# A change to a kernel

A Trainium2 kernel in raw Bass. Each change is traced through the code before it is run; then its result is given, and at the end why.

## The inputs

The reference program's inputs, by name, type and shape:

~~~text
x: float32 [8, 1024, 64]
adj: float32 [1024, 1024]
L0_gnn_H: float32 [1024, 64]
L0_gnn_W: float32 [64, 64]
L0_gnn_W_ind: float32 [64, 64]
L0_gnn_a_node: float32 [64]
L0_gnn_a_gn: float32 [64]
L0_gnn_a_ge: float32 [64]
L0_gnn_fcW: float32 [64, 128]
L0_gnn_fcb: float32 [128]
L0_gnn_av: float32 [128]
L1_gnn_node_embeddings: float32 [1024, 16]
L1_gnn_Wq: float32 [64, 64]
L1_gnn_bq: float32 [64]
L1_gnn_Wk: float32 [64, 64]
L1_gnn_bk: float32 [64]
L1_gnn_Wv: float32 [64, 64]
L2_gnn_embedding: float32 [1024, 16]
L2_gnn_weight: float32 [16, 3, 64, 64]
L2_gnn_bias: float32 [16, 64]
L3_gnn_net_params: float32 [8192]
~~~

## The kernel

This version passes the check below. Parts that the changes do not touch are left out, as marked.

~~~python
from contextlib import ExitStack
import concourse.bass as bass
from concourse import mybir
F32 = mybir.dt.float32
F32R = mybir.dt.float32r
BF16 = mybir.dt.bfloat16
I32 = mybir.dt.int32
ALU = mybir.AluOpType
ACT = mybir.ActivationFunctionType
AX = mybir.AxisListType
P = 128
B = 8
N = 1024
F = 64
E = 64
NT = N // P
BP = B // 2
BF = B * F
HALF = N // 2
D = 16
CHUNKS = 3
ROUND = CHUNKS * P
ROUNDS = -(-P * E // ROUND)
NEG = -1e9
BIG = 3e38
OUT = -1e30
EPS = 1e-5
C_ID = 0
C_ID2 = C_ID + P
C_ONE = C_ID2 + P
C_BEFORE = C_ONE + P
C_TRI = C_BEFORE + P
C_STEP = C_TRI + NT + 1
C_IOTA = C_STEP + ROUNDS + 1
C_PJ = C_IOTA + ROUND
C_M1 = C_PJ + CHUNKS * (ROUNDS + 1)
C_NEGH = C_M1 + 1
CW = C_NEGH + 2 * NT
W_H = 0
# ... lines 40 to 46 stand in the diff
W_GE = W_AV + 1
W_Q = W_GE + F
W_K = W_Q + P
W_V = W_K + P
W_BQ = W_V + P
W_BK = W_BQ + 1
W_EMB = W_BK + 1
W_L3 = W_EMB + NT * D
WW = W_L3 + 2 * P
def program(nc, x_nat, x_tr, adj_tr, h_nat, h_tr, consts, weights, w01, w2, emb_bias, out):
    ctx = ExitStack()
    with ctx:
        def sb(name, shape, dt=F32):
            return ctx.enter_context(nc.sbuf_tensor(name, shape, dt))
        stage_sems = []
        def sem(name):
            stage_sems.append(nc.alloc_semaphore(name))
            return stage_sems[-1]
# ... lines 65 to 68 left out
        PS = ctx.enter_context(nc.psum_tensor("PS", [P, 8, 512], F32))
        ADJH = sb("ADJH", [P, NT, N], F32R)
        ADJL = sb("ADJL", [P, NT, N], F32R)
        CN = sb("CN", [P, CW])
        WT = sb("WT", [P, WW])
        SLOT = NT * BF
        SLOTS_IN_ARENA = 7
        arena_at = -(-nc.sbuf_base // 32) * 32
        arena = sb("arena", [P, SLOTS_IN_ARENA * SLOT])
        def rounded(name, column, shape):
            n = 1
            for k in shape[1:]:
                n *= k
            assert column + n <= SLOTS_IN_ARENA * SLOT
            return nc.alloc_sbuf_tensor_at(name, shape, F32R, offset=arena_at + 4 * column)
# ... lines 84 to 87 left out
        ident = CN[:, C_ID:C_ID + P]
        ones = CN[:, C_ONE:C_ONE + P]
        def bits(ap):
            return ap.bitcast(F32)
        def wt(at, n, rows=P):
            return WT[0:rows, at:at + n]
        def tile(t):
            return slice(t * P, (t + 1) * P)
        def groups(ap):
            return ap.rearrange("p (b f) -> p b f", f=F)
        def spread(ap, n=F):
            return ap.unsqueeze(2).broadcast_to([ap.shape[0], ap.shape[1], n])
# ... lines 100 to 107 left out
        def link(dve, ins):
            ln_count[0] += 1
            ins.then_inc(ln_step, 1)
            dve.wait_ge(ln_step, ln_count[0])
# ... lines 112 to 115 left out
        def norm_scales(dve, n, at=0, sign=0.5):
# ... lines 117 to 125 left out
            dve.tensor_scalar(v, v, 1.0 / F, EPS, ALU.mult, ALU.add).then_inc(ln_var, 1)
        ln_var = ctx.enter_context(nc.semaphore("ln_var"))
        ln_rstd = ctx.enter_context(nc.semaphore("ln_rstd"))
        def norm_rstd(pool, n, at, nth):
            pool.wait_ge(ln_var, nth)
            pool.tensor_tensor(LN_Y[:, at:at + n], LN_V[:, at:at + n], CN[:, C_NEGH:C_NEGH + n], ALU.pow).then_inc(ln_rstd, 1)
# ... lines 132 to 139 left out
        def adjacent(pe, rest, t, acc, high, low, parts=None):
            for m in range(NT):
                if parts:
                    pe.wait_ge(parts[0], parts[2] + m + 1)
                pe.matmul(acc, ADJH[:, m, tile(t)], high(m), start=(m == 0), stop=False, skip_group_check=True)
            with pe.If(rest > 0):
                for m in range(NT):
                    pe.matmul(acc, ADJL[:, m, tile(t)], high(m), start=False, stop=False, skip_group_check=True)
            for m in range(NT):
                if parts:
                    pe.wait_ge(parts[1], parts[2] + m + 1)
                ins = pe.matmul(acc, ADJH[:, m, tile(t)], low(m), start=False, stop=(m == NT - 1), skip_group_check=True)
            return ins
        XN = node_major(5)
        XT = feature_major(0)
        HP = node_major(2)
        XWH = rounded("XWH", 5 * SLOT, [P, NT, BF])
        XWL = rounded("XWL", 6 * SLOT, [P, NT, BF])
        IND = node_major(3)
        RAW = arena[:, 3 * SLOT:4 * SLOT].rearrange("p (r n) -> p r n", n=N)
# ... lines 160 to 172 stand in the diff
                    for i in range(2))
        hN = arena[:, 4 * SLOT + 3 * N:4 * SLOT + 3 * N + NT * E].rearrange("p (t e) -> p t e", e=E)
        limN = arena[:, 4 * SLOT + 3 * N + NT * E:5 * SLOT].rearrange("p (t e) -> p t e", e=E)
        degH = sb("degH", [P, NT])
        none = sb("none", [P, NT])
        degE = sb("degE", [P, NT])
        degS = sb("degS", [P, NT])
        LO = sb("LO", [P, NT])
        HI = sb("HI", [P, NT])
        kst = sb("kst", [NT, ROUNDS])
        kq = sb("kq", [NT, 1])
        first_i = sb("first_i", [1, NT + 1], I32)
        nmx = sb("nmx", [P, BP])
# ... lines 186 to 191 stand in the diff
                            for i in range(4))
        HET = arena[:, edges_at + 4 * edge_cols:edges_at + 5 * edge_cols].rearrange("p (a c) -> p a c", c=P)
        THE = arena[:, edges_at + 5 * edge_cols:edges_at + 7 * edge_cols].rearrange("p (a c) -> p a c", c=P)
        ae = sb("ae", [P, BP])
        SM = sb("SM", [P, 17])
        AGBD = sb("AGBD", [P, B, F])
        DG = arena[:, SLOT:SLOT + B * E].rearrange("p (b e) -> p b e", e=E)
# ... lines 199 to 205 stand in the diff
            sem(s) for s in ("consts_in", "early_in", "weights_in", "x_in", "hT_in", "hN_in", "one_ready"))
        xT_in = [sem(f"xT_in{q}") for q in range(BP)]
        adj_in = [sem(f"adj_in{i}") for i in range(4)]
        adjh_ready, adjl_ready, rest_seen, rest_ready, xwh_ready = (
# ... lines 210 to 219 stand in the diff
        heT_ready, heT_out, fce_ready, the_done, se_ready, sm_ready, seB_ready, seB_out = (
            sem(s) for s in ("heT_ready", "heT_out", "fce_ready", "the_done", "se_ready", "sm_ready", "seB_ready", "seB_out"))
        zero_set, dstep, degT_ready, kq_ready, first_ready, sl = (
            sem(s) for s in ("zero_set", "dstep", "degT_ready", "kq_ready", "first_ready", "sl"))
# ... lines 224 to 231 stand in the diff
                for q in range(BP):
                    sp.dma_start(XT[:, q, :], x_tr[q * P:(q + 1) * P, :]).then_inc(xT_in[q], 16)
                sp.dma_start(hN, h_nat.rearrange("(t p) e -> p t e", p=P)).then_inc(hN_in, 16)
                for t in range(NT):
                    if t >= 4:
                        sp.wait_ge(adjl_ready, t - 3)
                    sp.dma_start(RAW[:, t % 4, :], adj_tr[t * P:(t + 1) * P, :]).then_inc(adj_in[t % 4], 16)
            @block.gpsimd
            def _(pool):
                pool.memset(SM[:, :], 0.0).then_inc(sl, 1)
                pool.memset(AGBD[:, :, :], 0.0).then_inc(zero_set, 1)
                pool.memset(HM[:, :, :], 0.0).then_inc(zero_set, 1)
                pool.memset(zero16[:, :], 0.0).then_inc(zero_set, 1)
                pool.wait_ge(sl, 1)
                pool.memset(SM[0:64, 16:17], 1.0).then_inc(zero_set, 1)
                for t in range(NT):
                    pool.wait_ge(adj_in[t % 4], 16 * (t // 4 + 1))
                    pool.wait_ge(adjh_ready, t + 1)
                    pool.tensor_tensor(ADJL[:, t, :], RAW[:, t % 4, :], bits(ADJH[:, t, :]), ALU.subtract).then_inc(adjl_ready, 1)
            @block.scalar
            def _(act):
                act.dma_start(WT[:, 0:W_EARLY], weights[:, 0:W_EARLY]).then_inc(early_in, 16)
                act.dma_start(maskT, h_tr).then_inc(hT_in, 16)
                act.dma_start(CN[:, :], consts).then_inc(consts_in, 16)
                act.dma_start(WT[:, W_EARLY:WW], weights[:, W_EARLY:WW]).then_inc(weights_in, 16)
                def split_adj(t):
                    act.wait_ge(adj_in[t % 4], 16 * (t // 4 + 1))
                    act.activation(ADJH[:, t, :], RAW[:, t % 4, :], ACT.Copy).then_inc(adjh_ready, 1)
                def h_copy(t):
                    act.wait_ge(h_ready, t + 1)
                    act.activation(HP[:, t, :], PS[:, 2 + t % 2, :], ACT.Copy, bias=1.0).then_inc(h_out, 1)
                def likely_nodes(q):
                    act.wait_ge(ex_max, q + 1)
# ... lines 265 to 318 stand in the diff
                split_adj(7)
# ... lines 320 to 336 stand in the diff
            def _(dve):
                def link(ins):
                    dn[0] += 1
                    ins.then_inc(dstep, 1)
                    dve.wait_ge(dstep, dn[0])
                def rest_seen_in(t):
                    dve.wait_ge(adjl_ready, t + 1)
                    dve.tensor_reduce(rest_max[:, t:t + 1], bits(ADJL[:, t, :]), AX.X, ALU.max,
# ... lines 345 to 412 stand in the diff
                xw_low(1)
# ... lines 414 to 442 stand in the diff
                    ins = dve.tensor_copy(SM[r, B + par:2 * B:2], PS[r, 5, 0:BP])
# ... lines 444 to 506 stand in the diff
                def xw_tile(t):
# ... lines 508 to 576 stand in the diff
                    ins = pe.matmul(PS[:, 5, q:q + 1], THE[:, q, :], wt(W_AV, 1), start=True, stop=True)
# ... lines 578 to 584 stand in the diff
        HPH = rounded("HPH", 0, [P, NT, BF])
        HPL = rounded("HPL", 2 * SLOT, [P, NT, BF])
        S1 = arena[:, 6 * SLOT:6 * SLOT + CHUNKS * BF].rearrange("p (c k) -> p c k", k=BF)
        AGS = rounded("AGS", 6 * SLOT + CHUNKS * BF, [P, BF])
        AGM1 = rounded("AGM1", 6 * SLOT + CHUNKS * BF + BF, [P, BF])
        SELF = rounded("SELF", 6 * SLOT + CHUNKS * BF + 2 * BF, [P, CHUNKS, P])
        SELG = rounded("SELG", 6 * SLOT + CHUNKS * BF + 2 * BF + ROUND, [P, CHUNKS, P])
        NSG = rounded("NSG", 6 * SLOT + CHUNKS * BF + 2 * BF + 2 * ROUND, [P, CHUNKS, P])
        S0 = arena[:, 4 * SLOT:4 * SLOT + CHUNKS * BF].rearrange("p (c k) -> p c k", k=BF)
        NSF = arena[:, 4 * SLOT + CHUNKS * BF:4 * SLOT + CHUNKS * BF + ROUND].rearrange("p (c n) -> p c n", n=P)
        EST = arena[:, 4 * SLOT + CHUNKS * BF + ROUND:4 * SLOT + CHUNKS * BF + 2 * ROUND].rearrange("p (c n) -> p c n", n=P)
        NST = arena[:, 4 * SLOT + 3 * N + BF:4 * SLOT + 3 * N + BF + ROUND].rearrange("p (c n) -> p c n", n=P)
# ... lines 597 to 607 left out
        fold_ready, agh_ready, agl_ready, agn_ready, hph_ready, hpl_ready = (
            sem(s) for s in ("fold_ready", "agh_ready", "agl_ready", "agn_ready", "hph_ready", "hpl_ready"))
        ns_half, ns_ready, r_ready, nt_ready, nst_out, est_ready, sT_ready, self_ready, nsg_ready, selg_ready, small_ready = (
            sem(s) for s in ("ns_half", "ns_ready", "r_ready", "nt_ready", "nst_out", "est_ready", "sT_ready", "self_ready",
                             "nsg_ready", "selg_ready", "small_ready"))
        ts_ready, lg_ready, thh_ready, xc_ready, be_ready, cc_ready, gath_ready, m_ready, z_ready, e_ready, t_ready, w_ready = (
            sem(s) for s in ("ts_ready", "lg_ready", "thh_ready", "xc_ready", "be_ready", "cc_ready", "gath_ready", "m_ready",
                             "z_ready", "e_ready", "t_ready", "w_ready"))
        acc_done, acc_out, rn_ready, g_done = (sem(s) for s in ("acc_done", "acc_out", "rn_ready", "g_done"))
# ... lines 617 to 626 left out
        with nc.Block() as block:
# ... lines 628 to 633 left out
            def _(pe):
# ... lines 635 to 676 left out
                pe.nop().then_inc(acc_done, 1)
                for t in range(NT):
# ... lines 679 to 683 left out
                    with pe.Fori(first[t], first[t + 1]) as j:
# ... lines 685 to 707 left out
                        for c in range(CHUNKS):
                            ins = pe.matmul(PS[:, 7, ZN_AT:ZN_AT + B], NST[:, c, :], CC[:, c, :], start=False, stop=True,
                                            skip_group_check=True)
                        ins.then_inc(acc_done, 1)
            @block.vector
            def _(dve):
# ... lines 714 to 732 left out
                dve.tensor_tensor(AGS[64:128, :], PS[64:128, 7, :], bits(AGS[64:128, :]), ALU.subtract).then_inc(agl_ready, 1)
# ... lines 734 to 739 left out
                for t in range(NT):
                    with dve.Fori(first[t], first[t + 1]) as j:
                        k_next, t_next = next_round(j, t, first)
                        at = t_next * (ROUNDS + 1) + k_next
                        def mix(c, nth):
                            dve.wait_ge(gath_ready, CHUNKS * j + nth)
                            dve.tensor_tensor(groups(S0[:, c, :]), groups(PS[:, bank_of[c], :]), spread(BE[:, c, :]),
                                              ALU.mult).then_inc(m_ready, 1)
                        def shift(c, nth):
                            dve.wait_ge(m_ready, CHUNKS * j + nth)
# ... lines 750 to 963 left out
                def turn(q):
                    if q >= 1:
                        pe.wait_ge(gT_o, q)
                    for t in range(NT):
                        ins = pe.transpose(PS[:, t // 4, (t % 4) * P:(t % 4 + 1) * P], GN[:, t, tile(q)], ident)
                    ins.then_inc(gT_r, 1)
                    if q >= 1:
                        pe.wait_ge(iT_o, q)
                    for t in range(NT):
                        ins = pe.transpose(PS[:, 2 + t // 4, (t % 4) * P:(t % 4 + 1) * P], IND[:, t, tile(q)], ident)
                    ins.then_inc(iT_r, 1)
# ... lines 975 to 1011 left out
        NMX, ZZ, RZ = SMALLS
# ... lines 1013 to 1329 left out
        with nc.Block() as block:
# ... lines 1331 to 1579 left out
            def _(pe):
# ... lines 1581 to 1607 left out
                def turn(t):
                    at = turn_banks.start
                    banks_free(unit(t, 0) - 2 if t else 0)
                    pe.wait_ge(xx_ready, 2 * t + 2)
                    for b in range(B):
                        ins = pe.transpose(PS[:, at + b // 4, tile(b % 4)], XX[:, b, :, :].rearrange("p k f -> p (k f)"), ident)
                    ins.then_inc(kT_ready, 1)
# ... lines 1615 to 1653 left out
                def spread_nodes(u, nodes, halves=range(2)):
# ... lines 1655 to 1657 left out
                    for half in halves:
# ... lines 1659 to 1663 left out
                        if last:
                            with pe.If(rest > 0):
                                for m in range(NT):
                                    pe.matmul(acc[:, half, :], NH[:, m, tile(q)], ADJL[:, m, c], start=False, stop=False,
                                              skip_group_check=True)
                        for m in nodes:
                            if u == 0 and half == 0:
                                pe.wait_ge(n_l, m + 1)
                            ins = pe.matmul(acc[:, half, :], NL[:, m, tile(q)], ADJH[:, m, c], start=False, stop=(m == NT - 1),
                                            skip_group_check=True)
# ... lines 1674 to 1716 left out
def kernel(**inputs):
# ... lines 1718 to 1723 left out
    consts[:, C_ID2:C_ID2 + P] = np.tile(np.eye(F), (2, 2))
# ... lines 1725 to 1729 left out
    consts[:, C_PJ:C_M1] = np.arange(1, ROUND * (ROUNDS + 1) + 1).reshape(CHUNKS * (ROUNDS + 1), P).T
# ... lines 1731 to 1733 left out
    def diagonal(at, w):
        n = w.shape[1]
        weights[0:64, at:at + n] = w
        weights[64:128, at + n:at + 2 * n] = w
    def twice(at, w):
        weights[0:64, at:at + w.shape[1]] = w
        weights[64:128, at:at + w.shape[1]] = w
    diagonal(W_H, a["L0_gnn_W"])
# ... lines 1742 to 1750 stand in the diff
    weights[:, W_AV] = a["L0_gnn_av"]
    weights[:, W_GE:W_GE + F] = a["L0_gnn_a_ge"][None, :]
    diagonal(W_Q, a["L1_gnn_Wq"])
    diagonal(W_K, a["L1_gnn_Wk"])
    diagonal(W_V, a["L1_gnn_Wv"])
    twice(W_BQ, a["L1_gnn_bq"][:, None])
    twice(W_BK, a["L1_gnn_bk"][:, None])
    weights[:, W_EMB:W_EMB + NT * D] = a["L2_gnn_embedding"].reshape(NT, P, D).transpose(1, 0, 2).reshape(P, NT * D)
    l3 = a["L3_gnn_net_params"].reshape(2, F, F)
    diagonal(W_L3, l3[0])
    diagonal(W_L3 + P, l3[1])
# ... lines 1762 to 1780 left out
~~~

## The check

Each version is built for the chip and then run in the instruction-level simulator with its race detector on. The run must end, and the outputs must be finite and agree with the reference within bounds. A version can fail by a data race, a semaphore race, a deadlock, NaN or inf, wrong values, a read of memory that it has not written, or a refusal by the build. The simulator fills memory that was never written with NaN and refuses most reads of bytes that still belong to an earlier tile. The race detector takes semaphore waits and drains, with what follows from them, as order. Queue order serves between TensorE's matmuls and transposes, except in the row-tile case below; on another engine it does not order a compute instruction's write after an earlier compute instruction's read, whatever the distance. It also counts as data races, when nothing orders them, two engines on one PSUM bank and 32-partition quadrant, reads included; two matmuls from different row tiles of one tiling mode into one bank and quadrant; and two Pool instructions in which different Q7 cores both read or both write the same 16 partitions, the cores being counted from each operand's start partition. A wait on an engine's compute instruction covers its earlier compute instructions. Most reads of SBUF or PSUM bytes last written under another tensor's name are refused, padding included.

## Change 1, to the kernel above

~~~diff
--- before.py
+++ after.py
@@ -40,7 +40,7 @@
 W_IND = W_H + P
 W_HT = W_IND + P
 W_A16 = W_HT + P
-W_EARLY = W_A16 + 2 * B * BP
+W_EARLY = W_A16 + F * BP
 W_FC = W_EARLY
 W_FCB = W_FC + 2 * P
 W_AV = W_FCB + 1
@@ -160,13 +160,12 @@
         EX = feature_major(1)
         ET = arena[:, 6 * SLOT:7 * SLOT].rearrange("p (t q c) -> p t q c", t=NT, q=BP)
         ROWS = 2 * B
-        SC = arena[0:ROWS, 5 * SLOT:5 * SLOT + N]
-        LK = arena[0:ROWS, 5 * SLOT + N:5 * SLOT + 2 * N]
-        PICK = arena[0:ROWS, 5 * SLOT + 2 * N:5 * SLOT + 2 * N + BF]
-        maskT = arena[0:E, 4 * SLOT:4 * SLOT + N]
-        OUTB = nc.alloc_sbuf_tensor_at("OUTB", [E, N], BF16, offset=arena_at + 4 * (4 * SLOT + N))
-        IDB = nc.alloc_sbuf_tensor_at("IDB", [E, P], BF16, offset=arena_at + 4 * (4 * SLOT + N + HALF))
-        WS = arena[:, 4 * SLOT + N + HALF + F:4 * SLOT + N + HALF + F + BP * ROWS].rearrange("p (q c) -> p q c", c=ROWS)
+        SC = arena[0:F, 5 * SLOT:5 * SLOT + N]
+        LK = arena[0:F, 5 * SLOT + N:5 * SLOT + 2 * N]
+        maskT = arena[64:128, 4 * SLOT:4 * SLOT + N]
+        TERMS = rounded("TERMS", 4 * SLOT + N, [P, N])
+        PICK = rounded("PICK", 5 * SLOT + 2 * N, [P, BF])
+        WS = arena[:, 5 * SLOT + 2 * N + BF:5 * SLOT + 2 * N + BF + BP * F].rearrange("p (q c) -> p q c", c=F)
         eff = arena[:, 4 * SLOT + 2 * N:4 * SLOT + 2 * N + NT * E]
         P1 = arena[:, 4 * SLOT + 2 * N + NT * E:4 * SLOT + 3 * N].rearrange("p (t e) -> p t e", e=E)
         LOT, HIT = (arena[:, 4 * SLOT + 3 * N + i * NT * (ROUNDS + 1):4 * SLOT + 3 * N + (i + 1) * NT * (ROUNDS + 1)]
@@ -186,6 +185,7 @@
         Zs = sb("Zs", [P, BP])
         rZ = sb("rZ", [P, BP])
         rdg = sb("rdg", [P, NT])
+        DIAG = arena[:, SLOT:SLOT + N].rearrange("p (t c) -> p t c", c=P)
         HM = sb("HM", [P, NT, 17])
         edges_at, edge_cols = SLOT + SLOT // 2, BP * F
         AG, AGM, AEX, HE = (arena[:, edges_at + i * edge_cols:edges_at + (i + 1) * edge_cols].rearrange("p (q f) -> p q f", f=F)
@@ -199,7 +199,7 @@
         SEB = arena[:, SLOT + B * E:SLOT + 2 * B * E].rearrange("p (b e) -> p b e", e=E)
         LGM = arena[:, SLOT + 2 * B * E:SLOT + 4 * B * E].rearrange("p (a b e) -> p a b e", a=2, e=E)
         zero16 = sb("zero16", [P, 512], BF16)
-        ONR = sb("ONR", [P, 2], F32R)
+        ONR = rounded("ONR", 4 * SLOT + 2 * N, [P, P])
         rest_max = sb("rest_max", [P, NT + 1])
         has_rest = sb("has_rest", [1, 1], I32)
         consts_in, early_in, weights_in, x_in, hT_in, hN_in, one_ready = (
@@ -210,10 +210,11 @@
             sem(s) for s in ("adjh_ready", "adjl_ready", "rest_seen", "rest_ready", "xwh_ready"))
         h_ready, h_out, xw_ready, xw_out = sem("h_ready"), sem("h_out"), sem("xw_ready"), sem("xw_out")
         pick_ready, mask_ready, ws_ready, ws_out = sem("pick_ready"), sem("mask_ready"), sem("ws_ready"), sem("ws_out")
-        sc_ready, sc_out, lk_out, lg_in, ex_max, ex_done = (
-            sem(s) for s in ("sc_ready", "sc_out", "lk_out", "lg_in", "ex_max", "ex_done"))
+        sc_ready, sc_out, lk_out, high_out, low_out, lg_in, ex_max, ex_done = (
+            sem(s) for s in ("sc_ready", "sc_out", "lk_out", "high_out", "low_out", "lg_in", "ex_max", "ex_done"))
         hg_ready, hg_out = sem("hg_ready"), sem("hg_out")
-        ind_ready, ind_scale, ind_out = sem("ind_ready"), sem("ind_scale"), sem("ind_out")
+        ind_ready, deg_ready, diag_ready, rdg_ready, ind_out = (
+            sem(s) for s in ("ind_ready", "deg_ready", "diag_ready", "rdg_ready", "ind_out"))
         et_ready, et_outA, et_outD = sem("et_ready"), sem("et_outA"), sem("et_outD")
         rz_ready, agg_ready, agg_out, aex_done, he_ready = (
             sem(s) for s in ("rz_ready", "agg_ready", "agg_out", "aex_done", "he_ready"))
@@ -224,8 +225,13 @@
         dn = [0]
         def logit_banks(q):
             return PS[:, 4 + 2 * (q % 2):6 + 2 * (q % 2), :]
+        TURNS = (0, 2, 1, 3)
         def turn_bank(q):
-            return 2 * (q % 2)
+            return (0, 0, 4, 6)[q]
+        def xw_bank(t):
+            return 4 + t % 4
+        def ind_bank(t):
+            return (t + 2) % 4
         with nc.Block() as block:
             @block.sync
             def _(sp):
@@ -265,54 +271,61 @@
                     act.activation(EX[:, q, :], logit_banks(q).rearrange("p a n -> p (a n)"), ACT.Exp, bias=nmx[:, q:q + 1],
                                    accum_out=Zs[:, q:q + 1]).then_inc(ex_done, 1)
                 def turned_copy(q):
-                    act.wait_ge(et_ready, q + 1)
+                    act.wait_ge(et_ready, TURNS.index(q) + 1)
                     act.activation(ET[:, 0:4, q, :], PS[:, turn_bank(q), :].rearrange("p (t c) -> p t c", c=P),
                                    ACT.Copy).then_inc(et_outA, 1)
                 def xw_high(t):
                     act.wait_ge(xw_ready, t + 1)
-                    act.activation(XWH[:, t, :], PS[:, t % 4, :], ACT.Copy).then_inc(xwh_ready, 1)
-                for half in range(2):
+                    act.activation(XWH[:, t, :], PS[:, xw_bank(t), :], ACT.Copy).then_inc(xwh_ready, 1)
+                def scores_copy(half):
                     act.wait_ge(sc_ready, half + 1)
-                    act.activation(SC[:, half * HALF:(half + 1) * HALF], PS[0:ROWS, half, :], ACT.Copy).then_inc(sc_out, 1)
+                    act.activation(SC[:, half * HALF:(half + 1) * HALF], PS[0:F, half, :], ACT.Copy).then_inc(sc_out, 1)
+                def scores_high(half):
+                    s = slice(half * HALF, (half + 1) * HALF)
+                    act.wait_ge(lk_out, half + 1)
+                    act.activation(TERMS[0:F, s], LK[:, s], ACT.Copy).then_inc(high_out, 1)
+                scores_copy(0)
+                scores_copy(1)
+                scores_high(0)
                 h_copy(0)
+                scores_high(1)
                 h_copy(1)
                 act.wait_ge(hg_ready, 1)
                 act.wait_ge(zero_set, 2)
                 act.activation(HM[:, :, 0:B], PS[:, 0, 0:NT * ROWS].rearrange("p (t c) -> p t c", c=ROWS)[:, :, B:ROWS],
                                ACT.Copy, scale=0.5).then_inc(hg_out, 1)
+                h_copy(2)
                 likely_nodes(0)
-                h_copy(2)
                 likely_nodes(1)
                 h_copy(3)
-                split_adj(0)
                 likely_nodes(2)
                 turned_copy(0)
                 h_copy(4)
+                likely_nodes(3)
+                split_adj(0)
                 h_copy(5)
+                turned_copy(2)
+                turned_copy(1)
+                h_copy(6)
                 split_adj(1)
-                h_copy(6)
+                turned_copy(3)
                 h_copy(7)
-                split_adj(2)
-                likely_nodes(3)
-                turned_copy(1)
-                turned_copy(2)
-                split_adj(3)
-                turned_copy(3)
-                for t in range(4, 7):
+                for t in range(2, 7):
                     split_adj(t)
                 def industry_out(t):
-                    act.wait_ge(ind_scale, t + 1)
-                    act.activation(IND[:, t, :], PS[:, 2 + t % 2, :], ACT.Copy, bias=1.0,
+                    act.wait_ge(rdg_ready, 1)
+                    act.wait_ge(ind_ready, t + 1)
+                    act.activation(IND[:, t, :], PS[:, ind_bank(t), :], ACT.Copy, bias=1.0,
                                    scale=rdg[:, t:t + 1]).then_inc(ind_out, 1)
+                xw_high(0)
                 act.wait_ge(agg_ready, 1)
                 act.wait_ge(rz_ready, 1)
                 for q in range(BP):
                     for par in range(2):
                         r = slice(64 * par, 64 * par + 64)
-                        ins = act.activation(AG[r, q, :], PS[r, 4, q * P + 64 * par:q * P + 64 * par + 64],
+                        ins = act.activation(AG[r, q, :], PS[r, 2, q * P + 64 * par:q * P + 64 * par + 64],
                                              ACT.Copy, scale=rZ[r, q:q + 1])
                 ins.then_inc(agg_out, 1)
-                xw_high(0)
                 xw_high(1)
                 act.wait_ge(agg_out, 1)
                 act.activation(AEX[:, :, :], AG[:, :, :], ACT.Exp, bias=CN[:, C_M1:C_M1 + 1]).then_inc(aex_done, 1)
@@ -320,17 +333,17 @@
                 for t in range(2, NT):
                     xw_high(t)
                 act.wait_ge(heT_ready, 1)
-                act.activation(HET[:, :, :], PS[:, 5, 0:2 * P].rearrange("p (a c) -> p a c", c=P),
+                act.activation(HET[:, :, :], PS[:, 6, 0:2 * P].rearrange("p (a c) -> p a c", c=P),
                                ACT.Copy).then_inc(heT_out, 1)
                 industry_out(0)
                 act.wait_ge(fce_ready, 1)
                 act.wait_ge(weights_in, 16)
                 for par in range(2):
-                    act.activation(THE[:, par:BP:2, :], PS[:, 6 + par, 0:2 * P].rearrange("p (a c) -> p a c", c=P), ACT.Tanh,
+                    act.activation(THE[:, par:BP:2, :], PS[:, 6 + par, 2 * P:4 * P].rearrange("p (a c) -> p a c", c=P), ACT.Tanh,
                                    bias=wt(W_FCB, 1)).then_inc(the_done, 1)
                 industry_out(1)
                 act.wait_ge(seB_ready, 1)
-                act.activation(SEB[:, :, :], PS[:, 5, :].rearrange("p (b e) -> p b e", e=E), ACT.Copy).then_inc(seB_out, 1)
+                act.activation(SEB[:, :, :], PS[:, 4, :].rearrange("p (b e) -> p b e", e=E), ACT.Copy).then_inc(seB_out, 1)
                 for t in range(2, NT):
                     industry_out(t)
             @block.vector
@@ -345,68 +358,44 @@
                                       apply_absolute_value=True).then_inc(rest_seen, 1)
                 def xw_low(t):
                     dve.wait_ge(xwh_ready, t + 1)
-                    dve.tensor_tensor(XWL[:, t, :], PS[:, t % 4, :], bits(XWH[:, t, :]), ALU.subtract).then_inc(xw_out, 1)
+                    dve.tensor_tensor(XWL[:, t, :], PS[:, xw_bank(t), :], bits(XWH[:, t, :]), ALU.subtract).then_inc(xw_out, 1)
                 def largest(q):
                     dve.wait_ge(lg_in, q + 1)
                     dve.tensor_reduce(nmx[:, q:q + 1], logit_banks(q).rearrange("p a n -> p (a n)"), AX.X, ALU.max,
                                       negate=True).then_inc(ex_max, 1)
                 def turned_copy(q):
-                    dve.wait_ge(et_ready, q + 1)
+                    dve.wait_ge(et_ready, TURNS.index(q) + 1)
                     dve.tensor_copy(ET[:, 4:8, q, :], PS[:, turn_bank(q) + 1, :].rearrange("p (t c) -> p t c", c=P)).then_inc(et_outD, 1)
                 dve.wait_ge(ws_ready, 1)
-                dve.tensor_copy(WS, PS[:, 7, 0:BP * ROWS].rearrange("p (q c) -> p q c", c=ROWS)).then_inc(ws_out, 1)
+                dve.tensor_copy(WS, PS[:, 7, 0:BP * F].rearrange("p (q c) -> p q c", c=F)).then_inc(ws_out, 1)
+                dve.wait_ge(consts_in, 16)
+                link(dve.tensor_copy(PICK[0:F, :].rearrange("p (b e) -> p b e", e=E), spread(CN[0:F, C_ID:C_ID + B], E)))
+                dve.tensor_copy(PICK[32:48, :].rearrange("p (b e) -> p b e", e=E), spread(CN[32:48, C_ID + 32:C_ID + 32 + B], E)).then_inc(pick_ready, 1)
+                dve.tensor_copy(PICK[64:128, :].rearrange("p (q c) -> p q c", c=P),
+                                CN[64:128, C_ID2:C_ID2 + P].unsqueeze(1).broadcast_to([F, BP, P])).then_inc(pick_ready, 1)
                 dve.wait_ge(hT_in, 16)
-                dve.tensor_scalar(OUTB[:, :], maskT, 0.0, OUT, ALU.is_le, ALU.mult).then_inc(mask_ready, 1)
-                dve.wait_ge(consts_in, 16)
-                dve.tensor_copy(IDB[:, :], CN[0:E, C_ID2:C_ID2 + P]).then_inc(mask_ready, 1)
-                dve.tensor_copy(PICK.rearrange("p (b e) -> p b e", e=E), spread(CN[0:ROWS, C_ID:C_ID + B], E)).then_inc(pick_ready, 1)
+                dve.tensor_scalar(TERMS[64:128, :], maskT, 0.0, OUT, ALU.is_le, ALU.mult).then_inc(mask_ready, 1)
                 for half in range(2):
                     s = slice(half * HALF, (half + 1) * HALF)
                     dve.wait_ge(sc_out, half + 1)
-                    dve.scalar_tensor_tensor(LK[:, s], PS[0:ROWS, half, :], 0.2, SC[:, s], ALU.mult, ALU.max).then_inc(lk_out, 1)
+                    dve.scalar_tensor_tensor(LK[:, s], PS[0:F, half, :], 0.2, SC[:, s], ALU.mult, ALU.max).then_inc(lk_out, 1)
+                for half in range(2):
+                    s = slice(half * HALF, (half + 1) * HALF)
+                    dve.wait_ge(high_out, half + 1)
+                    dve.tensor_tensor(TERMS[32:48, s], LK[32:48, s], bits(TERMS[32:48, s]), ALU.subtract).then_inc(low_out, 1)
                 largest(0)
                 largest(1)
-                dve.wait_ge(hN_in, 16)
-                link(dve.tensor_scalar(hN, hN, 0.0, None, ALU.is_gt))
-                dve.tensor_scalar(limN, hN, BIG, NEG, ALU.mult, ALU.add)
-                link(dve.tensor_reduce(degH[:, :], hN, AX.X, ALU.add))
                 largest(2)
                 turned_copy(0)
-                link(dve.tensor_scalar(none[:, :], degH[:, :], 0.0, None, ALU.is_equal))
-                dve.scalar_tensor_tensor(degE[:, :], none[:, :], float(E), degH[:, :], ALU.mult, ALU.add).then_inc(degT_ready, 1)
-                link(dve.tensor_tensor(eff.rearrange("p (t e) -> p t e", e=E), hN, spread(none[:, :], E), ALU.max))
-                dve.wait_ge(degT_ready, 1)
-                dve.tensor_tensor_scan(degS[:, :], CN[:, C_ONE:C_ONE + NT], degE[:, :], 0.0, ALU.mult, ALU.add)
-                link(dve.tensor_tensor_scan(P1.rearrange("p t e -> p (t e)"), CN[:, C_ONE:C_ONE + 1].broadcast_to([P, NT * E]), eff,
-                                            0.0, ALU.mult, ALU.add))
-                dve.tensor_copy(ONR[:, :], CN[:, C_ONE:C_ONE + 2]).then_inc(one_ready, 1)
-                rest_seen_in(0)
                 largest(3)
-                dve.wait_ge(kq_ready, 1)
-                dve.tensor_copy(LO[:, :], PS[:, 5, 0:NT])
-                link(dve.tensor_tensor(HI[:, :], PS[:, 5, 0:NT], degE[:, :], ALU.add))
-                link(dve.tensor_tensor(degS[:, :], HI[:, :], degS[:, :], ALU.subtract))
-                link(dve.tensor_scalar(kst[:, :], CN[0:NT, C_STEP:C_STEP + ROUNDS], PS[0:NT, 5, NT:NT + 1], None, ALU.is_lt))
-                dve.tensor_reduce(kq[:, :], kst[:, :], AX.X, ALU.add).then_inc(kq_ready, 1)
+                turned_copy(2)
                 turned_copy(1)
                 dve.wait_ge(ex_done, BP)
                 dve.reciprocal(rZ[:, :], Zs[:, :]).then_inc(rz_ready, 1)
-                turned_copy(2)
-                rest_seen_in(1)
+                rest_seen_in(0)
                 turned_copy(3)
-                dve.wait_ge(kq_ready, 3)
-                dve.tensor_copy(first_i[:, :], PS[0:1, 6, 0:NT + 1]).then_inc(first_ready, 1)
-                link(dve.tensor_tensor(P1, P1, spread(degS[:, :], E), ALU.add))
-                dve.tensor_tensor(P1, P1, eff.rearrange("p (t e) -> p t e", e=E), ALU.mult)
-                for table, at in ((LOT, LO), (HIT, HI)):
-                    dve.tensor_tensor(table.rearrange("p (t k) -> p t k", t=NT), spread(at[:, :], ROUNDS + 1),
-                                      CN[:, C_STEP:C_STEP + ROUNDS + 1].unsqueeze(1).broadcast_to([P, NT, ROUNDS + 1]), ALU.subtract)
-                for t in range(2, 5):
+                for t in range(1, 5):
                     rest_seen_in(t)
-                def industry_scale(t):
-                    dve.wait_ge(ind_ready, t + 1)
-                    link(dve.tensor_scalar(rdg[:, t:t + 1], PS[:, t % 2, 0:1], 1.0, None, ALU.max))
-                    dve.reciprocal(rdg[:, t:t + 1], rdg[:, t:t + 1]).then_inc(ind_scale, 1)
                 dve.wait_ge(agg_out, 1)
                 link(dve.tensor_scalar(AGM[:, :, :], AG[:, :, :], -1.0, None, ALU.add))
                 xw_low(0)
@@ -414,29 +403,52 @@
                 dve.wait_ge(aex_done, 1)
                 link(dve.tensor_scalar(AEX[:, :, :], AEX[:, :, :], 1.0, -1.0, ALU.min, ALU.add))
                 dve.tensor_tensor(HE[:, :, :], AEX[:, :, :], AGM[:, :, :], ALU.max).then_inc(he_ready, 1)
-                xw_low(2)
-                dve.wait_ge(weights_in, 16)
-                link(dve.tensor_tensor(AGM[:, :, :], AGM[:, :, :],
-                                       wt(W_GE, F).unsqueeze(1).broadcast_to([P, BP, F]), ALU.mult))
-                xw_low(3)
-                link(dve.tensor_reduce(ae[:, :], AGM[:, :, :], AX.X, ALU.add))
-                xw_low(4)
-                dve.wait_ge(zero_set, 4)
-                for par in range(2):
-                    r = slice(64 * par, 64 * par + 64)
-                    dve.tensor_scalar(SM[r, par:B:2], ae[r, :], 0.5, None, ALU.mult)
-                    dve.tensor_copy(AGBD[r, par:B:2, :], AG[r, :, :])
+                for t in range(2, 5):
+                    xw_low(t)
+                rest_seen_in(5)
                 xw_low(5)
-                rest_seen_in(5)
                 xw_low(6)
                 rest_seen_in(6)
                 xw_low(7)
                 rest_seen_in(7)
                 dve.wait_ge(rest_seen, NT)
                 dve.tensor_reduce(rest_max[:, NT:NT + 1], rest_max[:, 0:NT], AX.X, ALU.max).then_inc(rest_ready, 1)
+                dve.tensor_copy(ONR[:, :], ones).then_inc(one_ready, 1)
                 dve.wait_ge(rest_ready, 2)
-                dve.tensor_scalar(has_rest[:, :], PS[0:1, 4, 0:1], 0.0, None, ALU.is_gt).then_inc(rest_ready, 1)
-                industry_scale(0)
+                dve.tensor_scalar(has_rest[:, :], PS[0:1, 3, 0:1], 0.0, None, ALU.is_gt).then_inc(rest_ready, 1)
+                dve.wait_ge(weights_in, 16)
+                link(dve.tensor_tensor(AGM[:, :, :], AGM[:, :, :],
+                                       wt(W_GE, F).unsqueeze(1).broadcast_to([P, BP, F]), ALU.mult))
+                link(dve.tensor_reduce(ae[:, :], AGM[:, :, :], AX.X, ALU.add))
+                dve.wait_ge(zero_set, 4)
+                for par in range(2):
+                    r = slice(64 * par, 64 * par + 64)
+                    dve.tensor_scalar(SM[r, par:B:2], ae[r, :], 0.5, None, ALU.mult)
+                    dve.tensor_copy(AGBD[r, par:B:2, :], AG[r, :, :])
+                dve.wait_ge(hN_in, 16)
+                link(dve.tensor_scalar(hN, hN, 0.0, None, ALU.is_gt))
+                dve.tensor_scalar(limN, hN, BIG, NEG, ALU.mult, ALU.add)
+                link(dve.tensor_reduce(degH[:, :], hN, AX.X, ALU.add))
+                link(dve.tensor_scalar(none[:, :], degH[:, :], 0.0, None, ALU.is_equal))
+                dve.scalar_tensor_tensor(degE[:, :], none[:, :], float(E), degH[:, :], ALU.mult, ALU.add).then_inc(degT_ready, 1)
+                dve.wait_ge(deg_ready, 1)
+                link(dve.tensor_tensor(DIAG, PS[:, 0:2, :].rearrange("p a (t c) -> p (a t) c", c=P),
+                                       ident.unsqueeze(1).broadcast_to([P, NT, P]), ALU.mult))
+                dve.tensor_reduce(rdg[:, :], DIAG, AX.X, ALU.add).then_inc(diag_ready, 1)
+                dve.wait_ge(diag_ready, 1)
+                link(dve.tensor_scalar(rdg[:, :], rdg[:, :], 1.0, None, ALU.max))
+                dve.reciprocal(rdg[:, :], rdg[:, :]).then_inc(rdg_ready, 1)
+                link(dve.tensor_tensor(eff.rearrange("p (t e) -> p t e", e=E), hN, spread(none[:, :], E), ALU.max))
+                dve.wait_ge(degT_ready, 1)
+                dve.tensor_tensor_scan(degS[:, :], CN[:, C_ONE:C_ONE + NT], degE[:, :], 0.0, ALU.mult, ALU.add)
+                link(dve.tensor_tensor_scan(P1.rearrange("p t e -> p (t e)"), CN[:, C_ONE:C_ONE + 1].broadcast_to([P, NT * E]), eff,
+                                            0.0, ALU.mult, ALU.add))
+                dve.wait_ge(kq_ready, 1)
+                dve.tensor_copy(LO[:, :], PS[:, 5, P:P + NT])
+                link(dve.tensor_tensor(HI[:, :], PS[:, 5, P:P + NT], degE[:, :], ALU.add))
+                link(dve.tensor_tensor(degS[:, :], HI[:, :], degS[:, :], ALU.subtract))
+                link(dve.tensor_scalar(kst[:, :], CN[0:NT, C_STEP:C_STEP + ROUNDS], PS[0:NT, 5, 2 * P:2 * P + 1], None, ALU.is_lt))
+                dve.tensor_reduce(kq[:, :], kst[:, :], AX.X, ALU.add).then_inc(kq_ready, 1)
                 dve.wait_ge(se_ready, 1)
                 for par in range(2):
                     r = slice(64 * par, 64 * par + 64)
@@ -444,63 +456,68 @@
                 link(ins)
                 dve.tensor_tensor(DG[:, :, :], CN[:, C_ID2:C_ID2 + E].unsqueeze(1).broadcast_to([P, B, E]),
                                   spread(SM[:, B:2 * B], E), ALU.mult).then_inc(sm_ready, 1)
-                industry_scale(1)
+                link(dve.tensor_tensor(P1, P1, spread(degS[:, :], E), ALU.add))
+                dve.tensor_tensor(P1, P1, eff.rearrange("p (t e) -> p t e", e=E), ALU.mult)
+                for table, at in ((LOT, LO), (HIT, HI)):
+                    dve.tensor_tensor(table.rearrange("p (t k) -> p t k", t=NT), spread(at[:, :], ROUNDS + 1),
+                                      CN[:, C_STEP:C_STEP + ROUNDS + 1].unsqueeze(1).broadcast_to([P, NT, ROUNDS + 1]), ALU.subtract)
+                dve.wait_ge(kq_ready, 3)
+                dve.tensor_copy(first_i[:, :], PS[0:1, 5, 3 * P:3 * P + NT + 1]).then_inc(first_ready, 1)
                 dve.wait_ge(seB_out, 1)
-                industry_scale(2)
                 for t in range(NT):
                     link(dve.tensor_tensor(LGM[:, t % 2, :, :], SEB[:, :, :],
                                            limN[:, t:t + 1, :].broadcast_to([P, B, E]), ALU.min))
                     dve.tensor_reduce(HM[:, t, B:2 * B], LGM[:, t % 2, :, :], AX.X, ALU.max, negate=True)
-                    if t % 3 == 2:
-                        industry_scale(3 + t // 3)
-                for t in range(5, NT):
-                    industry_scale(t)
             @block.tensor
             def _(pe):
+                def h_part(t, q):
+                    return pe.matmul(PS[:, 2 + t % 2, tile(q)], XT[:, q, tile(t)], wt(W_H, P), start=True, stop=True)
                 def node_scores():
                     pe.wait_ge(early_in, 16)
-                    pe.matmul(PS[:, 7, 0:BP * ROWS], wt(W_HT, P), wt(W_A16, BP * ROWS), start=True, stop=True).then_inc(ws_ready, 1)
+                    pe.matmul(PS[:, 7, 0:BP * F], wt(W_HT, P), wt(W_A16, BP * F), start=True, stop=True).then_inc(ws_ready, 1)
                     pe.wait_ge(ws_out, 1)
                     for q in range(BP):
                         pe.wait_ge(xT_in[q], 16)
                         for half in range(2):
-                            ins = pe.matmul(PS[0:ROWS, half, :], WS[:, q, :], XT[:, q, half * HALF:(half + 1) * HALF],
+                            ins = pe.matmul(PS[0:F, half, :], WS[:, q, :], XT[:, q, half * HALF:(half + 1) * HALF],
                                             start=(q == 0), stop=(q == BP - 1), skip_group_check=True)
                             if q == BP - 1:
                                 ins.then_inc(sc_ready, 1)
+                        for t in range(2):
+                            ins = h_part(t, q)
+                            if q == BP - 1:
+                                ins.then_inc(h_ready, 1)
                 def h_tile(t):
-                    if t >= 2:
-                        pe.wait_ge(h_out, t - 1)
+                    pe.wait_ge(h_out, t - 1)
                     for q in range(BP):
-                        ins = pe.matmul(PS[:, 2 + t % 2, tile(q)], XT[:, q, tile(t)], wt(W_H, P), start=True, stop=True)
+                        ins = h_part(t, q)
                     ins.then_inc(h_ready, 1)
                 def gate_nodes():
                     pe.wait_ge(consts_in, 16)
                     pe.wait_ge(sc_out, 2)
                     pe.wait_ge(lk_out, 1)
                     for t in range(NT):
-                        ins = pe.transpose(PS[:, 0, t * ROWS:(t + 1) * ROWS], SC[:, tile(t)], CN[0:ROWS, C_ID:C_ID + ROWS])
+                        ins = pe.transpose(PS[:, 0, t * ROWS:(t + 1) * ROWS], SC[0:ROWS, tile(t)], CN[0:ROWS, C_ID:C_ID + ROWS])
                     ins.then_inc(hg_ready, 1)
                 def logits(q):
-                    pe.wait_ge(mask_ready, 2)
-                    pe.wait_ge(pick_ready, 1)
-                    pe.wait_ge(lk_out, 2)
+                    if q == 0:
+                        pe.wait_ge(mask_ready, 1)
+                        pe.wait_ge(pick_ready, 2)
+                        pe.wait_ge(low_out, 2)
                     if q >= 2:
                         pe.wait_ge(ex_done, q - 1)
                     for half in range(2):
                         s = slice(half * HALF, (half + 1) * HALF)
-                        pe.matmul(logit_banks(q)[:, half, :], PICK[:, tile(q)], LK[:, s], start=True, stop=False, skip_group_check=True)
-                        ins = pe.matmul(logit_banks(q)[:, half, :], IDB[:, :], OUTB[:, s], start=False, stop=True, skip_group_check=True)
+                        ins = pe.matmul(logit_banks(q)[:, half, :], PICK[:, tile(q)], TERMS[:, s], start=True, stop=True)
                     ins.then_inc(lg_in, 1)
                 def turn(q):
                     pe.wait_ge(ex_done, q + 1)
                     if q == 0:
                         pe.wait_ge(hg_out, 1)
-                    elif q == 1:
-                        pe.wait_ge(h_out, NT)
-                    else:
-                        pe.wait_ge(et_outA, q - 1)
-                        pe.wait_ge(et_outD, q - 1)
+                        pe.wait_ge(lk_out, 2)
+                    if q == 1:
+                        pe.wait_ge(et_outA, 1)
+                        pe.wait_ge(et_outD, 1)
                     for t in range(NT):
                         ins = pe.transpose(PS[:, turn_bank(q) + t // 4, (t % 4) * P:(t % 4 + 1) * P], EX[:, q, tile(t)], ident)
                     ins.then_inc(et_ready, 1)
@@ -508,69 +525,73 @@
                     if t >= 4:
                         pe.wait_ge(xw_out, t - 3)
                     for q in range(BP):
-                        ins = pe.matmul(PS[:, t % 4, tile(q)], XT[:, q, tile(t)], wt(W_IND, P), start=True, stop=True)
+                        ins = pe.matmul(PS[:, xw_bank(t), tile(q)], XT[:, q, tile(t)], wt(W_IND, P), start=True, stop=True)
                     ins.then_inc(xw_ready, 1)
                 node_scores()
-                h_tile(0)
-                h_tile(1)
                 gate_nodes()
+                h_tile(2)
                 logits(0)
                 logits(1)
-                h_tile(2)
                 h_tile(3)
+                h_tile(4)
                 logits(2)
                 turn(0)
-                for t in range(4, NT):
-                    h_tile(t)
                 logits(3)
+                h_tile(5)
+                turn(2)
                 turn(1)
-                pe.wait_ge(degT_ready, 1)
-                pe.wait_ge(ex_done, 3)
-                pe.matmul(PS[:, 5, 0:NT], CN[:, C_BEFORE:C_BEFORE + P], degE[:, :], start=True, stop=True)
-                pe.matmul(PS[0:NT, 5, NT:NT + 1], degE[:, :], CN[:, C_ONE:C_ONE + 1], start=True, stop=True).then_inc(kq_ready, 1)
-                turn(2)
+                h_tile(6)
                 turn(3)
-                pe.wait_ge(kq_ready, 2)
-                pe.matmul(PS[0:1, 6, 0:NT + 1], kq[:, :], CN[0:NT, C_TRI:C_TRI + NT + 1], start=True, stop=True).then_inc(kq_ready, 1)
-                for q in range(BP):
-                    pe.wait_ge(et_outA, q + 1)
-                    pe.wait_ge(et_outD, q + 1)
+                h_tile(7)
+                pe.wait_ge(h_out, NT)
+                for nth, q in enumerate(TURNS):
+                    pe.wait_ge(et_outA, nth + 1)
+                    pe.wait_ge(et_outD, nth + 1)
                     for t in range(NT):
-                        ins = pe.matmul(PS[:, 4, tile(q)], ET[:, t, q, :], HP[:, t, tile(q)],
+                        ins = pe.matmul(PS[:, 2, tile(q)], ET[:, t, q, :], HP[:, t, tile(q)],
                                         start=(t == 0), stop=(t == NT - 1))
                 ins.then_inc(agg_ready, 1)
                 for t in range(NT):
                     xw_tile(t)
+                pe.wait_ge(rest_ready, 1)
+                pe.matmul(PS[0:1, 3, 0:1], rest_max[:, NT:NT + 1], CN[:, C_ONE:C_ONE + 1], start=True, stop=True).then_inc(rest_ready, 1)
+                pe.wait_ge(rest_ready, 3)
+                rest = pe.value_load(has_rest[0:1, 0:1], min_val=0, max_val=1)
+                pe.wait_ge(one_ready, 1)
+                for half in range(2):
+                    c = slice(half * HALF, (half + 1) * HALF)
+                    for m in range(NT - 1):
+                        pe.matmul(PS[:, half, :], ONR[:, :], ADJH[:, m, c], start=(m == 0), stop=False, skip_group_check=True)
+                    with pe.If(rest > 0):
+                        for m in range(NT):
+                            pe.matmul(PS[:, half, :], ONR[:, :], ADJL[:, m, c], start=False, stop=False, skip_group_check=True)
+                    ins = pe.matmul(PS[:, half, :], ONR[:, :], ADJH[:, NT - 1, c], start=False, stop=True, skip_group_check=True)
+                ins.then_inc(deg_ready, 1)
+                pe.wait_ge(xw_out, NT)
                 pe.wait_ge(he_ready, 1)
                 for a in range(2):
-                    ins = pe.transpose(PS[:, 5, tile(a)], HE[:, 2 * a:2 * a + 2, :].rearrange("p a f -> p (a f)"), ident)
+                    ins = pe.transpose(PS[:, 6, tile(a)], HE[:, 2 * a:2 * a + 2, :].rearrange("p a f -> p (a f)"), ident)
                 ins.then_inc(heT_ready, 1)
-                pe.wait_ge(agg_out, 1)
-                pe.wait_ge(rest_ready, 1)
-                pe.matmul(PS[0:1, 4, 0:1], rest_max[:, NT:NT + 1], CN[:, C_ONE:C_ONE + 1], start=True, stop=True).then_inc(rest_ready, 1)
-                pe.wait_ge(rest_ready, 3)
-                rest = pe.value_load(has_rest[0:1, 0:1], min_val=0, max_val=1)
+                pe.wait_ge(degT_ready, 1)
+                pe.matmul(PS[:, 5, P:P + NT], CN[:, C_BEFORE:C_BEFORE + P], degE[:, :], start=True, stop=True)
+                pe.matmul(PS[0:NT, 5, 2 * P:2 * P + 1], degE[:, :], CN[:, C_ONE:C_ONE + 1], start=True, stop=True).then_inc(kq_ready, 1)
                 def industry(t):
                     if t == 0:
-                        pe.wait_ge(xw_out, NT)
-                        pe.wait_ge(one_ready, 1)
-                    if t >= 2:
-                        pe.wait_ge(ind_out, t - 1)
-                    deg = PS[:, t % 2, 0:2]
-                    for m in range(NT):
-                        pe.matmul(deg, ADJH[:, m, tile(t)], ONR[:, :], start=(m == 0), stop=False, skip_group_check=True)
-                    with pe.If(rest > 0):
-                        for m in range(NT):
-                            pe.matmul(deg, ADJL[:, m, tile(t)], ONR[:, :], start=False, stop=False, skip_group_check=True)
-                    adjacent(pe, rest, t, PS[:, 2 + t % 2, :], lambda m: XWH[:, m, :],
+                        pe.wait_ge(agg_out, 1)
+                    if t == 2:
+                        pe.wait_ge(diag_ready, 1)
+                    if t >= 4:
+                        pe.wait_ge(ind_out, t - 3)
+                    adjacent(pe, rest, t, PS[:, ind_bank(t), :], lambda m: XWH[:, m, :],
                              lambda m: XWL[:, m, :]).then_inc(ind_ready, 1)
                 industry(0)
                 pe.wait_ge(weights_in, 16)
-                pe.wait_ge(first_ready, 1)
                 pe.wait_ge(heT_out, 1)
                 for q in range(BP):
-                    ins = pe.matmul(PS[:, 6 + q % 2, tile(q // 2)], wt(W_FC + (q % 2) * P, P), HET[:, q // 2, :], start=True, stop=True)
+                    ins = pe.matmul(PS[:, 6 + q % 2, 2 * P + q // 2 * P:3 * P + q // 2 * P], wt(W_FC + (q % 2) * P, P), HET[:, q // 2, :], start=True, stop=True)
                 ins.then_inc(fce_ready, 1)
+                pe.wait_ge(kq_ready, 2)
+                pe.matmul(PS[0:1, 5, 3 * P:3 * P + NT + 1], kq[:, :], CN[0:NT, C_TRI:C_TRI + NT + 1], start=True, stop=True).then_inc(kq_ready, 1)
                 industry(1)
                 pe.wait_ge(the_done, 2)
                 for q in range(BP):
@@ -578,7 +599,7 @@
                 ins.then_inc(se_ready, 1)
                 industry(2)
                 pe.wait_ge(sm_ready, 1)
-                pe.matmul(PS[:, 5, :], ones, DG[:, :, :].rearrange("p b e -> p (b e)"), start=True, stop=True).then_inc(seB_ready, 1)
+                pe.matmul(PS[:, 4, :], ones, DG[:, :, :].rearrange("p b e -> p (b e)"), start=True, stop=True).then_inc(seB_ready, 1)
                 for t in range(3, NT):
                     industry(t)
         GN = node_major(1)
@@ -1742,9 +1763,9 @@
     diagonal(W_IND, a["L0_gnn_W_ind"])
     diagonal(W_HT, a["L0_gnn_W"].T)
     for q in range(BP):
-        at = W_A16 + 2 * B * q + 2 * q
-        diagonal(at, a["L0_gnn_a_node"][:, None])
-        diagonal(at + B, a["L0_gnn_a_gn"][:, None])
+        for at in (W_A16 + F * q, W_A16 + F * q + 32):
+            diagonal(at + 2 * q, a["L0_gnn_a_node"][:, None])
+            diagonal(at + B + 2 * q, a["L0_gnn_a_gn"][:, None])
     weights[0:64, W_FC:W_FC + P] = a["L0_gnn_fcW"]
     weights[64:128, W_FC + P:W_FC + 2 * P] = a["L0_gnn_fcW"]
     weights[:, W_FCB] = a["L0_gnn_fcb"]
~~~

### Trace

1. Hunks in order.
- `W_EARLY` gives the score weights F*BP = 256 columns.
- SC and LK become 64 rows. maskT moves to partitions 64-127. TERMS and PICK become F32R views, WS moves to slot 5, and OUTB and IDB go.
- DIAG is added in slot 1. ONR becomes [P, P] at 4*SLOT+2N.
- Semaphores high_out, low_out, deg_ready, diag_ready and rdg_ready replace ind_scale.
- TURNS, `turn_bank`, `xw_bank` and `ind_bank` set new banks.
- ACT is reordered, and AG now reads bank 2, HET bank 6, THE columns 256-511, SEB bank 4.
- DVE builds PICK and the mask and low rows of TERMS, and the degree and position work moves late.
- PE gets one logits matmul per half, broadcast degrees in banks 0 and 1, and kq work in bank 5.
- Host weights are duplicated at +32.

2. Layout (SLOT 4096, N 1024). In slot 4: maskT 0-1023, TERMS 1024-2047, eff 2048-2559, P1 2560-3071, hN 3072-3583, limN 3584-4095. ONR takes 2048-2175, inside eff. In slot 5: SC 0-1023, LK 1024-2047, PICK 2048-2559, WS 2560-2815. Among the buffers listed here, the only new overlap is ONR with eff. SBUF growth is 192 WT columns, 768 bytes; the total cannot be formed, since sizes are left out.

3. Is the K=128 logits product right? For pair q the host writes columns 2q and 2q+1 of WS[:, q, :], plus B, and again at +32; the other columns are taken as zero, since the initialisation is left out. SC rows 0-7 and 32-39 both hold node scores. `PICK[0:F]` is identity on rows 0-7 and zero on 8-63; after `link`, rows 32-47 get identity on 32-39. TERMS rows 0-63 are rounded LK, then rows 32-47 become LK minus its rounding. The product gives high plus low. Rows 64-127 add the mask through the tiled `np.eye(F)`, whose [64, 4, 128] shape fills 512 columns. Every row of both operands is written under its own name.

4. Are those writes ordered? DVE waits `high_out` before the low part; PE waits `mask_ready` 1, `pick_ready` 2 and `low_out` 2, and low_out 2 carries high_out 2. DVE's two SBUF inputs `LK[32:48]` and `TERMS[32:48]` start in the same quadrant. The mask op stays on partitions 64-127. Adding -1e30 in fp32 absorbs the score, so masked logits are all equal, and the products with zero are finite.

5. Score banks. Banks 0 and 1 accumulate scores while h_part puts closed groups into banks 2 and 3, so no first_mm clears an open group's bits.

6. Can the new order block? PE: scores, gate, h2 (h_out 1), logits 0 and 1, h3 (2), h4 (3), logits 2 (ex_done 1), turn 0, logits 3 (ex_done 2), h5 (4), turn 2 (ex_done 3), turn 1, h6 (5), turn 3 (ex_done 4), h7 (6). ACT: copies, high 0, h0, high 1, h1, gate copy, h2, likely 0, likely 1, h3, likely 2, turned 0, h4, likely 3, split 0, h5, turned 2, turned 1, h6, split 1, turned 3, h7. logits(0) needs high_out 2, which follows h0 only. likely 2 needs largest(2), which precedes DVE's turned 0. likely 3 needs DVE largest(3), after turned 0, which PE has issued before logits 3. h6 is issued after turn 1, matching ACT. DVE's rest_seen_in(0) before turned 3 needs split 0, already passed. No cycle.

7. Turn banks. Turn 0 and turn 1 share banks 0/1; turn 1 waits et_outA 1 and et_outD 1. Turn 2 takes 4/5 after ex_done 3, turn 3 takes 6/7 after ex_done 4. `TURNS.index(q) + 1` gives waits 1, 3, 2, 4 for q = 0..3, matching PE's increments; aggregation enumerates the same order. Its bank 2 is free after h_out 8.

8. xw banks 4-7: t=0..3 follow all four et_out counts; t=4 waits xw_out 1, t=7 waits xw_out 4. ACT's xw_high(0) now precedes agg_ready and writes XWH[0] over SC; SC's readers, the gate transposes and DVE, are behind hg_ready and lk_out 2. XWH[4] and XWH[5] cover PICK and WS, whose PE reads are behind lg_in 4 and ex_max 4. XWL over ET waits through agg_out.

9. Degrees. rest_ready 1 follows rest_seen 8, hence all ADJL and ADJH. Its matmul takes bank 3, free after h_out 8. ONR is written before one_ready. The sum of ADJH[:, m, c] under ones gives every partition all column sums; the diagonal mask leaves node t*128+p at rdg[p, t]. Banks 0 and 1 are free after turn 1's copies. DIAG covers slot 1 columns 0-1023, EX pair 0, already transposed. Its operands are one PSUM and one SBUF tensor, which the PSUM page of the Trainium skill permits.

10. Does eff destroy live ONR bytes? DVE writes eff only after `wait_ge(deg_ready, 1)`, the increment on the last ONR matmul. Later reads of eff are under arena. DG overwrites DIAG after diag_ready. LOT and HIT are 368 columns over hN, whose last reader, the eff op, is linked. limN's op is behind a later link.

11. Bank 5 carries three uses. Prefix results at 128-135 and 256 come after xw_out 8. DVE reads them before kq_ready 2. PE then writes 384-392, and later se at 0-3. Does se destroy the `first_i` source or collide with its read? first_mm clears bits, not data, and DVE reaches first_i only after se_ready; the next broadcast uses bank 4 instead. So removing PE's first_ready wait leaves no later PE write to bank 5 in this block.

12. Industry banks are 2, 3, 0, 1, then repeat. t=0 waits agg_out for bank 2; t=1 follows DVE's bank 3 read through rest_ready 3; t=2 waits diag_ready for banks 0 and 1; t=4 waits ind_out 1, t=7 waits ind_out 4. ACT reads rdg after rdg_ready, which DVE reaches without needing ACT's industry output. IND over RAW is behind all ADJL subtractions through that chain.

13. HET reads bank 6 columns 0-255; PE writes 256-511 of banks 6/7 after heT_out, and the THE slices agree for q=0 (256) and q=2 (384). SEB's bank 4 is behind xw_out 8.

14. Remaining edges: kq_ready alternates PE, DVE, PE with matching waits, and rest_ready DVE, PE, DVE. Any later uses of ONR would stand in left-out lines, so nothing is inferred about them.

15. No fault found in the printed lines. The riskiest new access is ONR inside eff, closed by DVE's `wait_ge(deg_ready, 1)`; next is first_i beside se in bank 5, closed by se_ready. Residual risk is numeric rounding, space and unseen lines. The forecast is a pass.

Verdict before the run: it passes the check (chance of passing: 82 in 100).

### Result

The version passed the check.

## Why change 1 passed

A near version read memory that it had not written, or went out of bounds:

~~~text
RuntimeError: Attempt to read data for sbuf tensor ONR_53 (id: 39) accessed memory that's potentially conflicting with
  - arena (line 60, 
~~~

From that version to this one:

~~~diff
--- before.py
+++ after.py
@@ -561,10 +561,11 @@
                 for half in range(2):
                     c = slice(half * HALF, (half + 1) * HALF)
-                    for m in range(NT):
+                    for m in range(NT - 1):
                         pe.matmul(PS[:, half, :], ONR[:, :], ADJH[:, m, c], start=(m == 0), stop=False, skip_group_check=True)
                     with pe.If(rest > 0):
                         for m in range(NT):
                             pe.matmul(PS[:, half, :], ONR[:, :], ADJL[:, m, c], start=False, stop=False, skip_group_check=True)
-                pe.nop().then_inc(deg_ready, 1)
+                    ins = pe.matmul(PS[:, half, :], ONR[:, :], ADJH[:, NT - 1, c], start=False, stop=True, skip_group_check=True)
+                ins.then_inc(deg_ready, 1)
                 pe.wait_ge(xw_out, NT)
                 pe.wait_ge(he_ready, 1)
~~~

The easiest place to break is ONR. `ONR = rounded("ONR", 4 * SLOT + 2 * N, [P, P])` lies on the first 128 columns of `eff`. DVE writes `eff` after `dve.wait_ge(deg_ready, 1)`, while PE reads ONR in every degree matmul.

The deciding rule is from the Trainium skill's PSUM page. A nop is a sequencer instruction and waits only for earlier instructions to be dispatched, so its increment is no completion signal; an increment on the matmul fires when that matmul completes.

The near version used `pe.nop().then_inc(deg_ready, 1)`. DVE could pass its wait and write `eff` with ONR matmuls still unfinished. The message names a read of ONR against `arena`; the writer is not printed, but it is likely the `eff` write.

The passing version holds back `ADJH[:, NT - 1, c]`, issues it after `pe.If(rest > 0)` with `stop=True`, and puts `ins.then_inc(deg_ready, 1)` on it. That matmul runs whether or not the branch is taken. Matmuls complete in program order, so the second half's last one covers all earlier ONR reads. The same increment orders DVE's DIAG read of banks 0 and 1.

On a chip. No chip run of this version is shown, and a pass in the simulator leaves that open.

The trace in hindsight. The forecast was right. Step 10 decided it: `eff` is written only after deg_ready, "the increment on the last ONR matmul". It did not say why the increment sits on a matmul and not on a trailing nop; the near version's run supplies that.

Step 2 is false in "SBUF growth is 192 WT columns, 768 bytes". The old `sb("ONR", [P, 2], F32R)` goes, freeing 8 bytes per partition, so the net is 760 before any padding.

Step 3 rested on the left-out initialisation of the weights. The pass settles the doubts of step 15 on rounding, space and unseen lines, for the checked inputs only.

To carry over. When a change places a TensorE operand on bytes that another engine later overwrites, check that the releasing semaphore is incremented by the last matmul reading it, by a later matmul, by a drain behind it or by an engine that has waited for one of these, outside any conditional block, and not by a bare trailing nop.
